# Context cross-attention, router and gated mixture of self-attention experts

A Trainium2 kernel in raw Bass, and a series of changes to it. Each change is traced through the code, then its result is given.

The kernel first loops over batches: normalisation, windowed cross-attention to the context, a tanh update of `acc`, and router logits, then picks two experts per token. It next runs every expert on every batch as one unit u, adding the gated attention output to `acc`. TensorE projects, packs and multiplies. ScalarE takes exponentials and empties some PSUM banks; VectorE adds biases, takes maxima and normalises; GpSimd splits fp32 queries and keys into bf16 parts; the sync engine issues the DMAs. Beyond each engine's program order, order comes from hand-counted semaphores: the shared banks `psM` have written and freed counts, `Step` makes an engine wait for its own instruction, and each row of negated maxima reaches `Qp` by a DMA counted on `mrow_in`.

## The inputs

The reference program's inputs, by name, type and shape:

~~~text
x: float32 [8, 256, 256]
ctx_1024: float32 [8, 77, 256]
condB_pt: float32 [8]
_lenS2: int32 [8]
L0_xcond_W_a: float32 [256, 256]
L0_xcond_W_c: float32 [256, 512]
L0_ffn_rW1: float32 [128, 256]
L0_ffn_rb1: float32 [128]
L0_ffn_ln_g: float32 [128]
L0_ffn_ln_b: float32 [128]
L0_ffn_rW2: float32 [8, 128]
L0_ffn_rb2: float32 [8]
L0_ffn_qW: float32 [8, 256, 256]
L0_ffn_qb: float32 [8, 256]
L0_ffn_kW: float32 [8, 256, 256]
L0_ffn_kb: float32 [8, 256]
L0_ffn_vW: float32 [8, 256, 256]
L0_ffn_vb: float32 [8, 256]
L0_ffn_oW: float32 [8, 256, 256]
L0_ffn_ob: float32 [8, 256]
~~~

## The kernel

This version passes the check below.

~~~python
from contextlib import ExitStack
import concourse.bass as bass
from concourse import mybir
ALU = mybir.AluOpType
ACT = mybir.ActivationFunctionType
AX = mybir.AxisListType
F32 = mybir.dt.float32
BF16 = mybir.dt.bfloat16
I32 = mybir.dt.int32
class Step:
    def __init__(self, eng, sem):
        self.eng, self.sem, self.done = eng, sem, 0
    def begin(self, turn, per):
        self.turn, self.per, self.local = turn, per, 0
    def __call__(self, ins, apart=None):
        self.local += 1
        ins.then_inc(self.sem, 1)
        self.eng.wait_ge(self.sem, self.turn * self.per + (self.done + self.local))
        if apart:
            apart(self.eng)
    def end(self, turns):
        assert self.local == self.per, self.local
        self.done += turns * self.per
def pixart_block(nc, x, ctx_e, ctx_t, p_t, src_len, waT, wcT, rw1T, rb1, ln_g, ln_b, rw2T, rb2,
                 qwT, qb, kwT, kb, vwT, vb, owT, ob, out):
    B, S, E = x.shape
    L = ctx_e.shape[1]
    NE = qwT.shape[0]
    R = rw1T.shape[1]
    H = 16
    D = E // H
    P = 128
    TT = S // P
    KT = E // P
    NT = B * TT
    G = 4
    NG = H // G
    V1 = D + 1
    KR = 6 * D
    KM = KR + 2
    SCALE = float(D) ** -0.5
    WINDOW, DEV_POW, NEG, EPS = 16.0, 128.0, 1e9, 1e-5
    assert TT == 2 and KT == 2 and NG == 4 and E == H * D and NE % 2 == 0 and R == P
    NJ = NE // 2
    SLOTS = [(0, 0), (1, 0), (0, 1), (1, 1), (0, 2), (2, 0)]
    with ExitStack() as st:
        def sb(name, shape, dt=F32):
            return st.enter_context(nc.sbuf_tensor(name, shape, dt))
        def psum(name):
            return st.enter_context(nc.psum_tensor(name, [P, 512], F32))
        def sem(name):
            return st.enter_context(nc.semaphore(name))
        acc = sb("acc", [P, NT, E])
        xT = sb("xT", [P, B, KT, S])
        gates = sb("gates", [P, NE * NT])
        ident = sb("ident", [P, P])
        ident_bf = sb("ident_bf", [P, P], BF16)
        enc = sb("enc", [L, E])
        encT = sb("encT", [P, KT, B * L])
        wa = sb("wa", [P, KT, E])
        wc = sb("wc", [P, 2 * KT, E])
        waenc = sb("waenc", [P, KT, B * L])
        pt = sb("pt", [P, B])
        len_i = sb("len_i", [P, B], I32)
        len_f = sb("len_f", [P, B])
        w_start = sb("w_start", [P, B])
        w_end = sb("w_end", [P, B])
        idx = sb("idx", [P, L])
        keep = sb("keep", [P, B, L])
        keep2 = sb("keep2", [P, B, L])
        fill = sb("fill", [P, B, L])
        gauss = sb("gauss", [P, B, L])
        rw1 = sb("rw1", [P, KT, R])
        rw2 = sb("rw2", [R, NE])
        rb1_b = sb("rb1_b", [P, R])
        lng_b = sb("lng_b", [P, R])
        lnb_b = sb("lnb_b", [P, R])
        rb2_b = sb("rb2_b", [P, NE])
        obr = sb("obr", [NE, E])
        mhalf = sb("mhalf", [P, TT])
        carry = sb("carry", [P, 16])
        stats = sb("stats", [P, TT, 6])
        mv = sb("mv", [P, TT, 2])
        veps = sb("veps", [P, TT])
        rstd = sb("rstd", [P, TT])
        hn = sb("hn", [P, TT, E])
        hnT = sb("hnT", [P, KT, S])
        sc = sb("sc", [P, TT, L])
        smx = sb("smx", [P, TT])
        ssum = sb("ssum", [P, TT])
        al = sb("al", [P, TT, L])
        alT = sb("alT", [L, S])
        cxT = sb("cxT", [P, KT, S])
        th = sb("th", [P, TT, E])
        rh = sb("rh", [P, TT, R])
        rhT = sb("rhT", [P, S])
        lg = sb("lg", [P, NT, NE])
        rank = sb("rank", [P, NE])
        pr = sb("pr", [P, NT, NE])
        pr2 = sb("pr2", [P, NT, NE])
        eq = sb("eq", [P, NT, NE])
        oh1 = sb("oh1", [P, NT, NE])
        oh2 = sb("oh2", [P, NT, NE])
        r1 = sb("r1", [P, NT])
        r2 = sb("r2", [P, NT])
        r3 = sb("r3", [P, NT])
        gt = sb("gt", [P, NT, NE])
        gT = sb("gT", [NE, NT, P])
        xs = [sb(f"xs{p}", [P, KT, S]) for p in range(2)]
        wqkv = [sb(f"wqkv{p}", [P, 3, KT, E]) for p in range(2)]
        bqkv = [sb(f"bqkv{p}", [P, 3, E]) for p in range(2)]
        wo = [sb(f"wo{p}", [P, KT, E]) for p in range(2)]
        q32 = sb("q32", [P, TT * H, D])
        k32 = sb("k32", [P, TT * H, D])
        res = sb("res", [P, TT * H, D])
        qpack = sb("qpack", [P, TT * H, KR], BF16)
        kpack = sb("kpack", [P, TT * H, KM], BF16)
        Qp = [sb(f"Qp{p}", [KM, H, S], BF16) for p in range(2)]
        Kp = [sb(f"Kp{p}", [KM, H, S], BF16) for p in range(2)]
        vaug = [sb(f"vaug{p}", [P, TT, H, V1]) for p in range(2)]
        negm = [sb(f"negm{p}", [P, TT, G]) for p in range(2)]
        mhl = [sb(f"mhl{p}", [P, TT, 2 * G], BF16) for p in range(2)]
        mT = [sb(f"mT{p}", [2 * G, S], BF16) for p in range(2)]
        NP_ = 4
        pexp = [sb(f"pexp{n}", [P, TT, S]) for n in range(NP_)]
        oun = sb("oun", [P, NG, S])
        rcp = sb("rcp", [P, TT, H])
        rgt = sb("rgt", [P, TT, H])
        onm = sb("onm", [P, TT, H, D])
        onT = sb("onT", [P, KT, S])
        NS = 3
        S_BANK, BACK = (0, 1, 2, 1), (4, 2, 4, 2)
        psS = [psum(f"psS{n}") for n in range(NS)]
        psT = [psum(f"psT{n}") for n in range(2)]
        psV = psum("psV")
        psM = [psum("psA"), psum("psB")]
        x_in, const_in, bc_in, enc_in = sem("x_in"), sem("const_in"), sem("bc_in"), sem("enc_in")
        w_in, wo_in, mrow_in, stored = sem("w_in"), sem("wo_in"), sem("mrow_in"), sem("stored")
        xs_in = [sem(f"xs_in{p}") for p in range(2)]
        ident_made, iota_made, pool_step = sem("ident_made"), sem("iota_made"), sem("pool_step")
        dve_step = sem("dve_step")
        masks_made, gauss_arg, gauss_made = sem("masks_made"), sem("gauss_arg"), sem("gauss_made")
        waenc_ps, waenc_made = sem("waenc_ps"), sem("waenc_made")
        var_made, rstd_made = sem("var_made"), sem("rstd_made")
        hn_made, hnT_ps, hnT_made = sem("hn_made"), sem("hnT_ps"), sem("hnT_made")
        score_ps, smax_made, sexp_made = sem("score_ps"), sem("smax_made"), sem("sexp_made")
        al_made, alT_ps, alT_made = sem("al_made"), sem("alT_ps"), sem("alT_made")
        cx_ps, cx_made, co_ps, tanh_made = sem("cx_ps"), sem("cx_made"), sem("co_ps"), sem("tanh_made")
        rh_ps, rh_made, rhT_ps, rhT_made, lg_ps = (sem("rh_ps"), sem("rh_made"), sem("rhT_ps"),
                                                   sem("rhT_made"), sem("lg_ps"))
        lsub_made, lexp_made, gt_made, gT_ps, gT_made, ob_ps, ob_added = (
            sem("lsub_made"), sem("lexp_made"), sem("gt_made"), sem("gT_ps"), sem("gT_made"),
            sem("ob_ps"), sem("ob_added"))
        xT_kept = sem("xT_kept")
        s_ps, max_made, t_ps, exp_made = sem("s_ps"), sem("max_made"), sem("t_ps"), sem("exp_made")
        pv_ps, oun_made = sem("pv_ps"), sem("oun_made")
        misc_ps = [sem("miscA_ps"), sem("miscB_ps")]
        misc_free = [sem("miscA_free"), sem("miscB_free")]
        mhl_made = sem("mhl_made")
        split_made = sem("split_made")
        ROW = [("v", 0, 0), ("m", 1, 1),
               ("m", 2, 0), ("k", 0, 1), ("q", 0, 0), ("k", 1, 1), ("q", 1, 0),
               ("m", 3, 1), ("k", 2, 0), ("q", 2, 1), ("k", 3, 0), ("q", 3, 1),
               ("m", 0, 0), ("pq", 0, 1), ("pk", 0, 0), ("t1", 0, 1), ("t1", 1, 0), ("t2", 0, 1), ("o", 0, 0)]
        AHEAD = {"pq": 2, "pk": 2, "v": 1, "k": 1, "q": 1}
        BEFORE = ([("pq", 0, -2), ("pk", 0, -2), ("v", 0, -1)]
                  + [(w, g, -1) for g in range(NG) for w in "kq"] + [("pq", 0, -1), ("pk", 0, -1), ("m", 0, -1)])
        bank_of = {(w, g): b for w, g, b in ROW}
        order_of = {(w, g): [e[:2] for e in ROW if e[2] == b].index((w, g)) for w, g, b in ROW}
        per_row = [sum(b == n for _, _, b in ROW) for n in range(2)]
        use_before, used = {}, [0, 0]
        for w, g, row in BEFORE:
            use_before[(w, g, row)] = used[bank_of[(w, g)]]
            used[bank_of[(w, g)]] += 1
        def use(what, g, u):
            row = u - (1 if what == "m" and g == 0 else AHEAD.get(what, 0))
            b = bank_of[(what, g)]
            if isinstance(row, int) and row < 0:
                return b, use_before[(what, g, row)]
            return b, row * per_row[b] + (used[b] + order_of[(what, g)])
        def bank_written(eng, what, g, u):
            b, n = use(what, g, u)
            eng.wait_ge(misc_ps[b], n + 1)
            return psM[b], misc_free[b]
        def open_bank(pe, what, g, u):
            b, n = use(what, g, u)
            if not (isinstance(n, int) and n == 0):
                pe.wait_ge(misc_free[b], n)
            return psM[b], misc_ps[b]
        def emptied(eng, what, g, u):
            b, n = use(what, g, u)
            eng.wait_ge(misc_free[b], n + 1)
        S_AHEAD = [(2, 0), (3, 0), (0, 1), (1, 1)]
        block = st.enter_context(nc.Block())
        carried = [0]
        def apart(eng):
            carried[0] += 1
            c = carried[0] % 8
            if eng.engine == nc.vector.engine:
                eng.memset(carry[:, c:c + 1], 0.0)
            else:
                eng.tensor_tensor(carry[:, 8 + c:9 + c], mhalf[:, 0:1], mhalf[:, 0:1], ALU.mult)
        @block.sync
        def _(sp):
            sp.dma_start(acc[:], x.rearrange("b (t p) e -> p (b t) e", p=P)).then_inc(x_in, 16)
            sp.dma_start(pt[:], p_t.partition_broadcast(P)).then_inc(bc_in, 16)
            sp.dma_start(len_i[:], src_len.partition_broadcast(P)).then_inc(bc_in, 16)
            for dst, src in ((encT, ctx_t.rearrange("(k p) n -> p k n", p=P)),
                             (wa, waT.rearrange("(k p) n -> p k n", p=P)),
                             (wc, wcT.rearrange("(k p) n -> p k n", p=P)),
                             (rw1, rw1T.rearrange("(k p) n -> p k n", p=P)),
                             (rw2, rw2T), (obr, ob),
                             (rb1_b, rb1.partition_broadcast(P)), (lng_b, ln_g.partition_broadcast(P)),
                             (lnb_b, ln_b.partition_broadcast(P)), (rb2_b, rb2.partition_broadcast(P))):
                sp.dma_start(dst[:], src).then_inc(const_in, 16)
            sp.dma_start(enc[:], ctx_e[0]).then_inc(enc_in, 16)
            with sp.Fori(1, B) as b:
                sp.wait_ge(cx_ps, b)
                sp.dma_start(enc[:], ctx_e[b]).then_inc(enc_in, 16)
            loads = [0]
            def load_qkv(p, jo):
                e = 2 * jo + p
                for n, (w, bias) in enumerate(((qwT, qb), (kwT, kb), (vwT, vb))):
                    sp.dma_start(wqkv[p][:, n], w[e].rearrange("(k p) o -> p k o", p=P)).then_inc(w_in, 16)
                    sp.dma_start(bqkv[p][:, n], bias[e].partition_broadcast(P)).then_inc(w_in, 16)
                loads[0] += 6 * 16
                sp.wait_ge(w_in, loads[0])
            def load_o(p, jo):
                sp.dma_start(wo[p][:], owT[2 * jo + p].rearrange("(k p) o -> p k o", p=P)).then_inc(wo_in, 16)
            def load_x(p, b):
                sp.dma_start(xs[p][:], xT[:, b]).then_inc(xs_in[p], 16)
            def send_max(p, g, u):
                emptied(sp, "m", g, u)
                n = 4 * u + g
                if not (isinstance(n, int) and n == 0):
                    sp.wait_ge(mrow_in, 16 * n)
                sp.dma_start(Qp[p][KR:KM, G * g:G * g + G, :], mT[g % 2][:]).then_inc(mrow_in, 16)
            for p in range(2):
                load_qkv(p, 0)
                load_o(p, 0)
            sp.wait_ge(wo_in, 32)
            sp.wait_ge(xT_kept, B)
            load_x(0, 0)
            load_x(1, 0)
            send_max(0, 0, 0)
            def row(jo, b, p):
                u = 2 * b + (2 * B * jo + p)
                send_max(p, 1, u)
                last = isinstance(b, int) and b == B - 1
                if last and jo + 1 < NJ:
                    load_qkv(p, jo + 1)
                load_x(p, 0 if last else b + 1)
                send_max(p, 2, u)
                send_max(p, 3, u)
                send_max(1 - p, 0, u + 1)
            for jo in range(NJ):
                for p in range(2):
                    row(jo, 0, p)
                with sp.Fori(1, B - 1) as b:
                    for p in range(2):
                        row(jo, b, p)
                for p in range(2):
                    row(jo, B - 1, p)
                    if jo + 1 < NJ:
                        bank, n = use("o", 0, 2 * B * (jo + 1) - 2 + p)
                        sp.wait_ge(misc_ps[bank], n + 1)
                        load_o(p, jo + 1)
                        if p == 1:
                            sp.wait_ge(wo_in, 32 * (jo + 2))
            emptied(sp, "o", 0, NE * B - 1)
            sp.dma_start(out.rearrange("b (t p) e -> p (b t) e", p=P), acc[:]).then_inc(stored, 16)
            sp.wait_ge(stored, 16)
            for p in range(2):
                sp.wait_ge(xs_in[p], 8 * NE * B + 16)
            sp.wait_ge(mrow_in, 16 * (4 * NE * B + 1))
        @block.gpsimd
        def _(pool):
            own = Step(pool, pool_step)
            own.begin(0, 3)
            own(pool.memset(ident[:], 0.0))
            own(pool.affine_select(out=ident[:], in_=ident[:], compare_op=ALU.not_equal, fill=1.0, base=0,
                                   pattern=[[-1, P]], channel_multiplier=1))
            pool.tensor_copy(ident_bf[:], ident[:]).then_inc(ident_made, 1)
            pool.iota(idx[:], pattern=[[1, L]], base=0, channel_multiplier=0,
                      allow_small_or_imprecise_dtypes=True).then_inc(iota_made, 1)
            pool.iota(rank[:], pattern=[[-1, NE]], base=NE, channel_multiplier=0,
                      allow_small_or_imprecise_dtypes=True).then_inc(iota_made, 1)
            pool.memset(kpack[:, :, KR:KM], 1.0)
            for p in range(2):
                pool.memset(vaug[p][:, :, :, D:V1], 1.0)
            own(pool.memset(mhalf[:], -0.5))
            own.end(1)
            with pool.Fori(0, B) as b:
                for n in range(3):
                    pool.wait_ge(var_made, 3 * b + (n + 1))
                    pool.tensor_tensor(rstd[:], veps[:], mhalf[:], ALU.pow).then_inc(rstd_made, 1)
                    if n == 1:
                        pool.wait_ge(hnT_made, 2 * b + 2)
                        apart(pool)
                        pool.tensor_copy(xT[:, b], hnT[:]).then_inc(xT_kept, 1)
            def slots(pack, which, m):
                at = [n for n, s in enumerate(SLOTS) if s[which] == m]
                if len(at) == 3 and at[1] - at[0] != at[2] - at[1]:
                    groups = [at[:2], at[2:]]
                else:
                    groups = [at]
                for g in groups:
                    step = D * (g[1] - g[0]) if len(g) > 1 else D
                    v = pack[:, :, D * g[0]:D * g[0] + D] if len(g) == 1 else \
                        pack[:, :, D * g[0]:D * g[0] + step * len(g)].rearrange(
                            "p n (c r) -> p n c r", c=len(g))[:, :, :, 0:D] \
                        if D * g[0] + step * len(g) <= pack.shape[2] else None
                    assert v is not None
                    yield v, len(g)
            def split(x32, pack, which, u, n, steps):
                emptied(pool, ("pq", "pk")[n], 0, u)
                apart(pool)
                last = None
                for m in range(3):
                    first = True
                    for v, k in slots(pack, which, m):
                        src = (x32 if m == 0 else res)[:]
                        if m == 2:
                            lead = pack[:, :, lead_col:lead_col + D]
                            last = pool.tensor_tensor(v, res[:], lead, ALU.subtract)
                        else:
                            if k > 1:
                                src = src.unsqueeze(2).to_broadcast([P, TT * H, k, D])
                            last = pool.tensor_copy(v, src)
                            if first:
                                steps(last, apart)
                                first = False
                    if m < 2:
                        lead_col = D * [i for i, s in enumerate(SLOTS) if s[which] == m][0]
                    if m == 0:
                        steps(pool.tensor_tensor(res[:], x32[:], pack[:, :, lead_col:lead_col + D], ALU.subtract),
                              apart)
                last.then_inc(split_made, 1)
            def unit(u, turn):
                own.begin(turn, 6)
                split(q32, qpack, 1, u, 0, own)
                split(k32, kpack, 0, u, 1, own)
            for u in range(2):
                unit(u, 0)
                own.end(1)
            with pool.Fori(0, NE * B) as i:
                unit(i + 2, i)
            own.end(NE * B)
        @block.tensor
        def _(pe):
            pe.wait_ge(ident_made, 1)
            pe.wait_ge(const_in, 16 * 10)
            half = B * L // 2
            for m in range(KT):
                for c in range(2):
                    for k in range(KT):
                        mm = pe.matmul(psS[0][:, 0:half] if (m, c) == (0, 0) else
                                       [psS[1], psS[2], psT[0]][2 * m + c - 1][:, 0:half],
                                       wa[:, k, m * P:m * P + P], encT[:, k, c * half:c * half + half],
                                       start=(k == 0), stop=(k == KT - 1))
                    mm.then_inc(waenc_ps, 1)
            pe.wait_ge(waenc_made, 4)
            with pe.Fori(0, B) as b:
                def turn(ps):
                    for k in range(KT):
                        for t in range(TT):
                            mm = pe.transpose(ps[:, k * S + t * P:k * S + t * P + P],
                                              hn[:, t, k * P:k * P + P], ident[:])
                    mm.then_inc(hnT_ps, 1)
                pe.wait_ge(hn_made, 2 * b + 1)
                turn(psS[0])
                pe.wait_ge(hnT_made, 2 * b + 1)
                for t in range(TT):
                    for k in range(KT):
                        mm = pe.matmul(psS[1][:, t * L:t * L + L], hnT[:, k, t * P:t * P + P],
                                       waenc[:, k, bass.ds(b * L, L)], start=(k == 0), stop=(k == KT - 1))
                mm.then_inc(score_ps, 1)
                pe.wait_ge(al_made, b + 1)
                for t in range(TT):
                    mm = pe.transpose(psS[2][0:L, t * P:t * P + P], al[:, t, :], ident[:])
                mm.then_inc(alT_ps, 1)
                pe.wait_ge(alT_made, b + 1)
                pe.wait_ge(enc_in, 16 * b + 16)
                for k in range(KT):
                    mm = pe.matmul(psT[0][:, k * S:k * S + S], enc[:, k * P:k * P + P], alT[:],
                                   start=True, stop=True)
                mm.then_inc(cx_ps, 1)
                pe.wait_ge(cx_made, b + 1)
                for t in range(TT):
                    for k in range(2 * KT):
                        src = cxT if k < KT else hnT
                        mm = pe.matmul(psT[1][:, t * E:t * E + E], src[:, k % KT, t * P:t * P + P], wc[:, k, :],
                                       start=(k == 0), stop=(k == 2 * KT - 1))
                mm.then_inc(co_ps, 1)
                pe.wait_ge(hn_made, 2 * b + 2)
                turn(psS[0])
                pe.wait_ge(hnT_made, 2 * b + 2)
                for t in range(TT):
                    for k in range(KT):
                        mm = pe.matmul(psS[1][:, t * R:t * R + R], hnT[:, k, t * P:t * P + P], rw1[:, k, :],
                                       start=(k == 0), stop=(k == KT - 1))
                mm.then_inc(rh_ps, 1)
                pe.wait_ge(rh_made, b + 1)
                for t in range(TT):
                    mm = pe.transpose(psS[2][:, t * P:t * P + P], rh[:, t, :], ident[:])
                mm.then_inc(rhT_ps, 1)
                pe.wait_ge(rhT_made, b + 1)
                for t in range(TT):
                    mm = pe.matmul(psV[:, t * NE:t * NE + NE], rhT[:, t * P:t * P + P], rw2[:],
                                   start=True, stop=True)
                mm.then_inc(lg_ps, 1)
            pe.wait_ge(gt_made, 1)
            banks = [psS[0], psS[1], psS[2], psT[0]]
            for t in range(NT):
                mm = pe.transpose(banks[t // 4][0:NE, (t % 4) * P:(t % 4) * P + P], gt[:, t, :], ident[:])
            mm.then_inc(gT_ps, 1)
            pe.wait_ge(gT_made, 1)
            for b in range(B):
                if b > 1:
                    pe.wait_ge(ob_added, b - 1)
                for t in range(TT):
                    mm = pe.matmul(psM[b % 2][:, t * E:t * E + E], gT[:, TT * b + t, :], obr[:],
                                   start=True, stop=True)
                mm.then_inc(ob_ps, 1)
            pe.wait_ge(ob_added, B)
            def project(what, n, p, u):
                ps, written = open_bank(pe, what, 0, u)
                for t in range(TT):
                    for k in range(KT):
                        mm = pe.matmul(ps[:, t * E:t * E + E], xs[p][:, k, t * P:t * P + P], wqkv[p][:, n, k, :],
                                       start=(k == 0), stop=(k == KT - 1))
                mm.then_inc(written, 1)
            def pack(what, g, u):
                src, rows = (kpack, KM) if what == "k" else (qpack, KR)
                pe.wait_ge(split_made, 2 * u + (2 if what == "k" else 1))
                ps, written = open_bank(pe, what, g, u)
                for h in range(G):
                    for t in range(TT):
                        c = h * S + t * P
                        mm = pe.transpose(ps[:].bitcast(BF16)[0:rows, c:c + P], src[:, t * H + G * g + h, :],
                                          ident_bf[:])
                mm.then_inc(written, 1)
            def turn_max(g, u):
                pe.wait_ge(mhl_made, 4 * u + g + 1)
                ps, written = open_bank(pe, "m", g, u)
                for t in range(TT):
                    mm = pe.transpose(ps[:].bitcast(BF16)[0:2 * G, t * P:t * P + P], mhl[g % 2][:, t, :], ident_bf[:])
                mm.then_inc(written, 1)
            def scores(p, g, j, u):
                h = G * g + j
                if j == 0 and g < 2:
                    emptied(pe, "k", g, u)
                    emptied(pe, "q", g, u)
                n = H * u + h
                back = BACK[j]
                if not (isinstance(n, int) and n < back):
                    pe.wait_ge(max_made, n - back + 1)
                for t in range(TT):
                    mm = pe.matmul(psS[S_BANK[j]][:, t * S:t * S + S], Qp[p][0:KR, h, t * P:t * P + P],
                                   Kp[p][0:KR, h, :], start=True, stop=True)
                mm.then_inc(s_ps, 1)
            def scores_T(p, h, u):
                for k in range(TT):
                    mm = pe.matmul(psT[h % 2][:, k * S:k * S + S], Kp[p][0:KM, h, k * P:k * P + P],
                                   Qp[p][0:KM, h, :], start=True, stop=True)
                mm.then_inc(t_ps, 1)
            def values(p, h, u):
                g, j = h // G, h % G
                if j == 0 and g > 0:
                    pe.wait_ge(oun_made, 4 * u + g)
                pe.wait_ge(exp_made, 16 * u + h + 1)
                for k in range(TT):
                    mm = pe.matmul(psV[32 * j:32 * j + V1, (g % 2) * S:(g % 2) * S + S],
                                   vaug[p][:, k, h, :], pexp[h % NP_][:, k, :],
                                   start=(k == 0), stop=(k == TT - 1))
                if j == G - 1:
                    mm.then_inc(pv_ps, 1)
            pe.wait_ge(xs_in[0], 16)
            project("pq", 0, 0, 0)
            project("pk", 1, 0, 0)
            project("v", 2, 0, 0)
            for g in range(NG):
                pack("k", g, 0)
                pack("q", g, 0)
            pe.wait_ge(xs_in[1], 16)
            project("pq", 0, 1, 1)
            project("pk", 1, 1, 1)
            for j in range(G):
                scores(0, 0, j, 0)
            turn_max(0, 0)
            for j in range(G):
                scores(0, 1, j, 0)
            def row(u, p):
                for g in range(NG):
                    sg, du = S_AHEAD[g]
                    su, spar = u + du, (p + du) % 2
                    pe.wait_ge(mrow_in, 64 * u + 16 * (g + 1))
                    for j in range(G):
                        scores(spar, sg, j, su)
                        h = G * g + j
                        scores_T(p, h, u)
                        if j > 0:
                            values(p, h - 1, u)
                        if j == 1:
                            mg, md = [(1, 0), (2, 0), (3, 0), (0, 1)][g]
                            turn_max(mg, u + md)
                        if j == 2:
                            if g == 0:
                                project("v", 2, 1 - p, u + 1)
                            elif g == 3:
                                pe.wait_ge(xs_in[p], 8 * (u - p) + 32)
                                project("pq", 0, p, u + 2)
                            else:
                                pack("k", 2 * g - 2, u + 1)
                                pack("q", 2 * g - 2, u + 1)
                    if g == 3:
                        project("pk", 1, p, u + 2)
                    elif g > 0:
                        pack("k", 2 * g - 1, u + 1)
                        pack("q", 2 * g - 1, u + 1)
                    values(p, G * g + G - 1, u)
                pe.wait_ge(oun_made, 4 * u + 4)
                for t in range(TT):
                    ps, written = open_bank(pe, "t1", t, u)
                    for g in range(NG):
                        mm = pe.transpose(ps[:, g * P:g * P + P], oun[:, g, t * P:t * P + P], ident[:])
                    mm.then_inc(written, 1)
                emptied(pe, "t1", 0, u)
                emptied(pe, "t1", 1, u)
                ps, written = open_bank(pe, "t2", 0, u)
                for k in range(KT):
                    for t in range(TT):
                        mm = pe.transpose(ps[:, k * S + t * P:k * S + t * P + P],
                                          onm[:, t, k * H // KT:(k + 1) * H // KT, :].rearrange("p h d -> p (h d)"),
                                          ident[:])
                mm.then_inc(written, 1)
                emptied(pe, "t2", 0, u)
                ps, written = open_bank(pe, "o", 0, u)
                for t in range(TT):
                    for k in range(KT):
                        mm = pe.matmul(ps[:, t * E:t * E + E], onT[:, k, t * P:t * P + P], wo[p][:, k, :],
                                       start=(k == 0), stop=(k == KT - 1))
                mm.then_inc(written, 1)
            with pe.Fori(0, NE * B // 2) as i:
                for p in range(2):
                    row(2 * i + p, p)
        @block.scalar
        def _(act):
            act.wait_ge(gauss_arg, 1)
            act.activation(gauss[:], gauss[:], ACT.Exp, scale=-1.0 / DEV_POW).then_inc(gauss_made, 1)
            half = B * L // 2
            for n in range(4):
                act.wait_ge(waenc_ps, n + 1)
                src = [psS[0], psS[1], psS[2], psT[0]][n]
                act.activation(waenc[:, n // 2, (n % 2) * half:(n % 2) * half + half], src[:, 0:half],
                               ACT.Copy).then_inc(waenc_made, 1)
            with act.Fori(0, B) as b:
                act.wait_ge(hnT_ps, 2 * b + 1)
                act.activation(hnT[:].rearrange("p k s -> p (k s)"), psS[0][:], ACT.Copy).then_inc(hnT_made, 1)
                act.wait_ge(smax_made, b + 1)
                for t in range(TT):
                    ins = act.activation(sc[:, t, :], sc[:, t, :], ACT.Exp, bias=smx[:, t:t + 1],
                                         accum_out=ssum[:, t:t + 1])
                    ins.then_inc(sexp_made, 1)
                act.wait_ge(alT_ps, b + 1)
                act.activation(alT[:], psS[2][0:L, 0:S], ACT.Copy).then_inc(alT_made, 1)
                act.wait_ge(cx_ps, b + 1)
                act.activation(cxT[:].rearrange("p k s -> p (k s)"), psT[0][:], ACT.Copy).then_inc(cx_made, 1)
                act.wait_ge(co_ps, b + 1)
                act.activation(th[:].rearrange("p k s -> p (k s)"), psT[1][:], ACT.Tanh).then_inc(tanh_made, 1)
                act.wait_ge(hnT_ps, 2 * b + 2)
                act.activation(hnT[:].rearrange("p k s -> p (k s)"), psS[0][:], ACT.Copy).then_inc(hnT_made, 1)
                act.wait_ge(rhT_ps, b + 1)
                act.activation(rhT[:], psS[2][:, 0:S], ACT.Copy).then_inc(rhT_made, 1)
            act.wait_ge(lsub_made, 1)
            act.activation(pr[:], lg[:], ACT.Exp).then_inc(lexp_made, 1)
            act.wait_ge(gT_ps, 1)
            for n in range(4):
                last = act.activation(gT[:, 4 * n:4 * n + 4, :].rearrange("p a b -> p (a b)"),
                                      [psS[0], psS[1], psS[2], psT[0]][n][0:NE, :], ACT.Copy)
            last.then_inc(gT_made, 1)
            def keep_q(p, g, u):
                ps, free = bank_written(act, "q", g, u)
                act.activation(Qp[p][0:KR, G * g:G * g + G, :].rearrange("p h s -> p (h s)"),
                               ps[:].bitcast(BF16)[0:KR, :], ACT.Copy).then_inc(free, 1)
            def keep_max(g, u):
                ps, free = bank_written(act, "m", g, u)
                act.activation(mT[g % 2][:], ps[:].bitcast(BF16)[0:2 * G, 0:S], ACT.Copy).then_inc(free, 1)
            for g in range(NG):
                keep_q(0, g, 0)
            keep_max(0, 0)
            def row(u, p):
                for g in range(NG):
                    for j in range(G):
                        h = G * g + j
                        act.wait_ge(t_ps, 16 * u + h + 1)
                        n = 16 * u + h
                        act.activation(pexp[h % NP_][:].rearrange("p k s -> p (k s)"), psT[h % 2][:],
                                       ACT.Exp, scale=SCALE).then_inc(exp_made, 1)
                        if j == 1:
                            mg, md = [(1, 0), (2, 0), (3, 0), (0, 1)][g]
                            keep_max(mg, u + md)
                        if j == 2 and g in (1, 2):
                            keep_q(1 - p, 2 * g - 2, u + 1)
                    if g in (1, 2):
                        keep_q(1 - p, 2 * g - 1, u + 1)
                    act.wait_ge(pv_ps, 4 * u + g + 1)
                    act.activation(oun[:, g, :], psV[:, (g % 2) * S:(g % 2) * S + S], ACT.Copy).then_inc(oun_made, 1)
                ps, free = bank_written(act, "t2", 0, u)
                act.activation(onT[:].rearrange("p k s -> p (k s)"), ps[:], ACT.Copy).then_inc(free, 1)
            with act.Fori(0, NE * B // 2) as i:
                for p in range(2):
                    row(2 * i + p, p)
        @block.vector
        def _(dve):
            own = Step(dve, dve_step)
            own.begin(0, 8)
            dve.memset(psV[:], 0.0)
            dve.wait_ge(iota_made, 2)
            dve.wait_ge(bc_in, 32)
            own(dve.tensor_scalar(w_start[:], pt[:], -WINDOW, 0.0, ALU.add, ALU.max))
            own(dve.tensor_scalar(w_end[:], pt[:], WINDOW, None, ALU.add))
            own(dve.tensor_copy(len_f[:], len_i[:]))
            own(dve.tensor_tensor(w_end[:], w_end[:], len_f[:], ALU.min))
            idx_b = idx[:].unsqueeze(1).to_broadcast([P, B, L])
            def per_batch(a):
                return a[:].unsqueeze(2).to_broadcast([P, B, L])
            own(dve.tensor_tensor(keep[:], idx_b, per_batch(w_start), ALU.is_ge))
            own(dve.tensor_tensor(keep2[:], idx_b, per_batch(w_end), ALU.is_le))
            own(dve.tensor_tensor(keep[:], keep[:], keep2[:], ALU.mult))
            dve.tensor_scalar(fill[:], keep[:], NEG, -NEG, ALU.mult, ALU.add)
            own(dve.tensor_tensor(gauss[:], idx_b, per_batch(pt), ALU.subtract))
            dve.tensor_tensor(gauss[:], gauss[:], gauss[:], ALU.mult).then_inc(gauss_arg, 1)
            own.end(1)
            dve.wait_ge(gauss_made, 1)
            dve.wait_ge(x_in, 16)
            dve.wait_ge(const_in, 160)
            def stats_of(tiles, n, b):
                for t in range(TT):
                    last = dve.bn_stats(stats[:, t, :], tiles[t])
                own(last, apart)
                for t in range(TT):
                    last = dve.bn_aggr(mv[:, t, :], stats[:, t, :])
                own(last)
                dve.tensor_scalar(veps[:], mv[:, :, 1], EPS, None, ALU.add).then_inc(var_made, 1)
                dve.wait_ge(rstd_made, 3 * b + (n + 1))
            def normalise(dst, tiles):
                for t in range(TT):
                    last = dve.tensor_scalar(dst[:, t, :], tiles[t], mv[:, t, 0:1], rstd[:, t:t + 1],
                                             ALU.subtract, ALU.mult)
                return last
            with dve.Fori(0, B) as b:
                own.begin(b, 16)
                tiles = [acc[:, TT * b + t, :] for t in range(TT)]
                stats_of(tiles, 0, b)
                normalise(hn, tiles).then_inc(hn_made, 1)
                dve.wait_ge(score_ps, b + 1)
                kb_ = keep[:, bass.ds(b, 1), :].to_broadcast([P, TT, L])
                fb_ = fill[:, bass.ds(b, 1), :].to_broadcast([P, TT, L])
                own(dve.tensor_tensor(sc[:], psS[1][:, 0:TT * L].rearrange("p (t l) -> p t l", t=TT), kb_, ALU.mult))
                own(dve.tensor_tensor(sc[:], sc[:], fb_, ALU.add))
                dve.tensor_reduce(smx[:], sc[:], AX.X, ALU.max, negate=True).then_inc(smax_made, 1)
                dve.wait_ge(sexp_made, TT * b + TT)
                own(dve.reciprocal(ssum[:], ssum[:]))
                own(dve.tensor_tensor(sc[:], sc[:], ssum[:].unsqueeze(2).to_broadcast([P, TT, L]), ALU.mult))
                dve.tensor_tensor(al[:], sc[:], gauss[:, bass.ds(b, 1), :].to_broadcast([P, TT, L]),
                                  ALU.mult).then_inc(al_made, 1)
                dve.wait_ge(tanh_made, b + 1)
                own(dve.tensor_tensor(acc[:, bass.ds(TT * b, TT), :], acc[:, bass.ds(TT * b, TT), :], th[:], ALU.add),
                    apart)
                stats_of(tiles, 1, b)
                normalise(hn, tiles).then_inc(hn_made, 1)
                dve.wait_ge(rh_ps, b + 1)
                rtiles = [rh[:, t, :] for t in range(TT)]
                own(dve.tensor_tensor(rh[:], psS[1][:, 0:TT * R].rearrange("p (t r) -> p t r", t=TT),
                                      rb1_b[:].unsqueeze(1).to_broadcast([P, TT, R]), ALU.add))
                stats_of(rtiles, 2, b)
                own(normalise(rh, rtiles))
                own(dve.tensor_tensor(rh[:], rh[:], lng_b[:].unsqueeze(1).to_broadcast([P, TT, R]), ALU.mult))
                own(dve.tensor_tensor(rh[:], rh[:], lnb_b[:].unsqueeze(1).to_broadcast([P, TT, R]), ALU.add))
                dve.tensor_scalar(rh[:], rh[:], 0.0, None, ALU.max).then_inc(rh_made, 1)
                dve.wait_ge(lg_ps, b + 1)
                own(dve.tensor_tensor(lg[:, bass.ds(TT * b, TT), :],
                                      psV[:, 0:TT * NE].rearrange("p (t e) -> p t e", t=TT),
                                      rb2_b[:].unsqueeze(1).to_broadcast([P, TT, NE]), ALU.add))
            own.end(B)
            def per_token(a):
                return a[:].unsqueeze(2).to_broadcast([P, NT, NE])
            rank_b = rank[:].unsqueeze(1).to_broadcast([P, NT, NE])
            own.begin(0, 18)
            own(dve.tensor_reduce(r1[:], lg[:], AX.X, ALU.max))
            dve.tensor_tensor(lg[:], lg[:], per_token(r1), ALU.subtract).then_inc(lsub_made, 1)
            dve.wait_ge(lexp_made, 1)
            own(dve.reduce_sum(r2[:], pr[:], AX.X))
            own(dve.reciprocal(r2[:], r2[:]))
            own(dve.tensor_tensor(pr[:], pr[:], per_token(r2), ALU.mult))
            def pick(src, top, one_hot):
                own(dve.tensor_reduce(top[:], src[:], AX.X, ALU.max))
                own(dve.tensor_tensor(eq[:], src[:], per_token(top), ALU.is_equal))
                own(dve.tensor_tensor(eq[:], eq[:], rank_b, ALU.mult))
                own(dve.tensor_reduce(r3[:], eq[:], AX.X, ALU.max))
                own(dve.tensor_tensor(one_hot[:], eq[:], per_token(r3), ALU.is_equal))
            pick(pr, r1, oh1)
            own(dve.scalar_tensor_tensor(pr2[:].rearrange("p a b -> p (a b)"), oh1[:].rearrange("p a b -> p (a b)"),
                                         -2.0, pr[:].rearrange("p a b -> p (a b)"), ALU.mult, ALU.add))
            pick(pr2, r2, oh2)
            own(dve.tensor_tensor(r1[:], r1[:], r2[:], ALU.add))
            own(dve.reciprocal(r1[:], r1[:]))
            own(dve.tensor_tensor(oh1[:], oh1[:], oh2[:], ALU.add))
            own.end(1)
            own.begin(0, 2)
            own(dve.tensor_tensor(oh1[:], oh1[:], pr[:], ALU.mult))
            dve.tensor_tensor(gt[:], oh1[:], per_token(r1), ALU.mult).then_inc(gt_made, 1)
            dve.wait_ge(gt_made, 1)
            own(dve.tensor_copy(gates[:].rearrange("p (e t) -> p t e", e=NE), gt[:]))
            own.end(1)
            for b in range(B):
                dve.wait_ge(ob_ps, b + 1)
                a = acc[:, TT * b:TT * b + TT, :]
                dve.tensor_tensor(a, a, psM[b % 2][:].rearrange("p (t e) -> p t e", t=TT),
                                  ALU.add).then_inc(ob_added, 1)
            def keep_32(what, n, dst, p, u):
                ps, free = bank_written(dve, what, 0, u)
                if not (isinstance(u, int) and u == 0):
                    dve.wait_ge(split_made, 2 * u)
                dve.tensor_tensor(dst[:].rearrange("p (t h) d -> p t (h d)", t=TT),
                                  ps[:].rearrange("p (t e) -> p t e", t=TT),
                                  bqkv[p][:, n, :].unsqueeze(1).to_broadcast([P, TT, E]),
                                  ALU.add).then_inc(free, 1)
            def keep_v(p, u):
                ps, free = bank_written(dve, "v", 0, u)
                dve.tensor_tensor(vaug[p][:, :, :, 0:D], ps[:].rearrange("p (t h d) -> p t h d", t=TT, h=H),
                                  bqkv[p][:, 2, :].rearrange("p (h d) -> p h d", h=H).unsqueeze(1)
                                  .to_broadcast([P, TT, H, D]), ALU.add).then_inc(free, 1)
            def keep_k(p, g, u):
                ps, free = bank_written(dve, "k", g, u)
                dve.tensor_copy(Kp[p][0:KM, G * g:G * g + G, :].rearrange("p h s -> p (h s)"),
                                ps[:].bitcast(BF16)[0:KM, :]).then_inc(free, 1)
            def head_max(g, j, u):
                dve.wait_ge(s_ps, 16 * u + G * g + j + 1)
                dve.tensor_reduce(negm[g % 2][:, :, j], psS[S_BANK[j]][:].rearrange("p (t s) -> p t s", t=TT), AX.X,
                                  ALU.max, negate=True).then_inc(max_made, 1)
            def split_max(g, u):
                dve.wait_ge(max_made, 16 * u + G * g + G)
                own(dve.tensor_copy(mhl[g % 2][:, :, 0:G], negm[g % 2][:]))
                dve.tensor_tensor(mhl[g % 2][:, :, G:2 * G], negm[g % 2][:], mhl[g % 2][:, :, 0:G],
                                  ALU.subtract).then_inc(mhl_made, 1)
            own.begin(0, 2)
            keep_32("pq", 0, q32, 0, 0)
            keep_32("pk", 1, k32, 0, 0)
            keep_v(0, 0)
            for g in range(NG):
                keep_k(0, g, 0)
            keep_32("pq", 0, q32, 1, 1)
            keep_32("pk", 1, k32, 1, 1)
            for g in range(2):
                for j in range(G):
                    head_max(g, j, 0)
                split_max(g, 0)
            own.end(1)
            def row(u, p, e, tile):
                for g in range(NG):
                    sg, du = S_AHEAD[g]
                    for j in range(G):
                        head_max(sg, j, u + du)
                        if j == 2:
                            if g == 0:
                                keep_v(1 - p, u + 1)
                            elif g == 3:
                                keep_32("pq", 0, q32, p, u + 2)
                            else:
                                keep_k(1 - p, 2 * g - 2, u + 1)
                    split_max(sg, u + du)
                    if g == 3:
                        keep_32("pk", 1, k32, p, u + 2)
                    elif g > 0:
                        keep_k(1 - p, 2 * g - 1, u + 1)
                for t in range(TT):
                    ps, free = bank_written(dve, "t1", t, u)
                    heads = ps[:].rearrange("p (h c) -> p h c", h=H)
                    own(dve.reciprocal(rcp[:, t, :], heads[:, :, D]))
                    own(dve.tensor_scalar(rgt[:, t, :], rcp[:, t, :], gates[:, bass.ds(e * NT + tile + t, 1)], None, ALU.mult))
                    dve.tensor_tensor(onm[:, t], heads[:, :, 0:D],
                                      rgt[:, t, :].unsqueeze(2).to_broadcast([P, H, D]), ALU.mult).then_inc(free, 1)
                ps, free = bank_written(dve, "o", 0, u)
                a = acc[:, bass.ds(tile, TT), :]
                dve.tensor_tensor(a, a, ps[:].rearrange("p (t e) -> p t e", t=TT), ALU.add).then_inc(free, 1)
            with dve.Fori(0, NJ) as jo:
                with dve.Fori(0, B) as b:
                    own.begin(jo * B + b, 2 * (NG + 2 * TT))
                    for p in range(2):
                        row(2 * B * jo + 2 * b + p, p, 2 * jo + p, TT * b)
            own.end(NJ * B)
def kernel(**inputs):
    import numpy as np
    import concourse.bacc as bacc
    from concourse.bass_utils import run_bass_kernel_spmd
    def turned(a):
        return np.ascontiguousarray(np.swapaxes(a, -1, -2))
    i = {k: np.asarray(v) for k, v in inputs.items()}
    f = {n: i["L0_ffn_" + n] for n in ("rW1", "rb1", "ln_g", "ln_b", "rW2", "rb2", "qW", "qb", "kW", "kb",
                                       "vW", "vb", "oW", "ob")}
    ctx = i["ctx_1024"]
    arrays = {
        "x": i["x"], "ctx_e": ctx,
        "ctx_t": np.ascontiguousarray(ctx.transpose(2, 0, 1).reshape(ctx.shape[2], -1)),
        "p_t": i["condB_pt"], "src_len": i["_lenS2"],
        "waT": turned(i["L0_xcond_W_a"]), "wcT": turned(i["L0_xcond_W_c"]),
        "rw1T": turned(f["rW1"]), "rb1": f["rb1"], "ln_g": f["ln_g"], "ln_b": f["ln_b"],
        "rw2T": turned(f["rW2"]), "rb2": f["rb2"],
        "qwT": turned(f["qW"]), "qb": f["qb"], "kwT": turned(f["kW"]), "kb": f["kb"],
        "vwT": turned(f["vW"]), "vb": f["vb"], "owT": turned(f["oW"]), "ob": f["ob"],
    }
    nc = bacc.Bacc("TRN2", target_bir_lowering=False, num_devices=1)
    args = {n: nc.dram_tensor("in_" + n, a.shape, mybir.dt.from_np(a.dtype), kind="ExternalInput").ap()
            for n, a in arrays.items()}
    out = nc.dram_tensor("out_0", i["x"].shape, F32, kind="ExternalOutput").ap()
    pixart_block(nc, out=out, **args)
    r = run_bass_kernel_spmd(nc, [{"in_" + n: np.ascontiguousarray(a) for n, a in arrays.items()}], core_ids=[0])
    return r.results[0]["out_0"]
~~~

## The check

Each version is built for the chip and then run in the instruction-level simulator with its race detector on. The run must end, and the outputs must be finite and agree with the reference within bounds. A version can fail by a data race (a PSUM bank conflict among them), a semaphore race, a deadlock, NaN or inf, wrong values, a read of memory that it has not written, or a refusal by the build. The simulator fills memory that was never written with NaN and refuses most reads of bytes that still belong to an earlier tile.

## Change 1, to the kernel above

~~~diff
--- before.py
+++ after.py
@@ -78,7 +78,7 @@
         rb2_b = sb("rb2_b", [P, NE])
         obr = sb("obr", [NE, E])
         mhalf = sb("mhalf", [P, TT])
-        carry = sb("carry", [P, 16])
+        carry = sb("carry", [P, 2])
         stats = sb("stats", [P, TT, 6])
         mv = sb("mv", [P, TT, 2])
         veps = sb("veps", [P, TT])
@@ -135,8 +135,7 @@
         psV = psum("psV")
         psM = [psum("psA"), psum("psB")]
         x_in, const_in, bc_in, enc_in = sem("x_in"), sem("const_in"), sem("bc_in"), sem("enc_in")
-        w_in, wo_in, mrow_in, stored = sem("w_in"), sem("wo_in"), sem("mrow_in"), sem("stored")
-        xs_in = [sem(f"xs_in{p}") for p in range(2)]
+        w_in, wo_in, xs_in, mrow_in, stored = sem("w_in"), sem("wo_in"), sem("xs_in"), sem("mrow_in"), sem("stored")
         ident_made, iota_made, pool_step = sem("ident_made"), sem("iota_made"), sem("pool_step")
         dve_step = sem("dve_step")
         masks_made, gauss_arg, gauss_made = sem("masks_made"), sem("gauss_arg"), sem("gauss_made")
@@ -192,14 +191,11 @@
             eng.wait_ge(misc_free[b], n + 1)
         S_AHEAD = [(2, 0), (3, 0), (0, 1), (1, 1)]
         block = st.enter_context(nc.Block())
-        carried = [0]
         def apart(eng):
-            carried[0] += 1
-            c = carried[0] % 8
-            if eng.engine == nc.vector.engine:
-                eng.memset(carry[:, c:c + 1], 0.0)
+            if eng is nc.vector or eng.engine == nc.vector.engine:
+                eng.memset(carry[:, 0:1], 0.0)
             else:
-                eng.tensor_tensor(carry[:, 8 + c:9 + c], mhalf[:, 0:1], mhalf[:, 0:1], ALU.mult)
+                eng.tensor_tensor(carry[:, 1:2], mhalf[:, 0:1], mhalf[:, 0:1], ALU.mult)
         @block.sync
         def _(sp):
             sp.dma_start(acc[:], x.rearrange("b (t p) e -> p (b t) e", p=P)).then_inc(x_in, 16)
@@ -213,8 +209,8 @@
                              (rb1_b, rb1.partition_broadcast(P)), (lng_b, ln_g.partition_broadcast(P)),
                              (lnb_b, ln_b.partition_broadcast(P)), (rb2_b, rb2.partition_broadcast(P))):
                 sp.dma_start(dst[:], src).then_inc(const_in, 16)
-            sp.dma_start(enc[:], ctx_e[0]).then_inc(enc_in, 16)
-            with sp.Fori(1, B) as b:
+            with sp.Fori(0, B) as b:
+                sp.wait_ge(x_in, 16)
                 sp.wait_ge(cx_ps, b)
                 sp.dma_start(enc[:], ctx_e[b]).then_inc(enc_in, 16)
             loads = [0]
@@ -228,12 +224,9 @@
             def load_o(p, jo):
                 sp.dma_start(wo[p][:], owT[2 * jo + p].rearrange("(k p) o -> p k o", p=P)).then_inc(wo_in, 16)
             def load_x(p, b):
-                sp.dma_start(xs[p][:], xT[:, b]).then_inc(xs_in[p], 16)
+                sp.dma_start(xs[p][:], xT[:, b]).then_inc(xs_in, 16)
             def send_max(p, g, u):
                 emptied(sp, "m", g, u)
-                n = 4 * u + g
-                if not (isinstance(n, int) and n == 0):
-                    sp.wait_ge(mrow_in, 16 * n)
                 sp.dma_start(Qp[p][KR:KM, G * g:G * g + G, :], mT[g % 2][:]).then_inc(mrow_in, 16)
             for p in range(2):
                 load_qkv(p, 0)
@@ -251,6 +244,8 @@
                     load_qkv(p, jo + 1)
                 load_x(p, 0 if last else b + 1)
                 send_max(p, 2, u)
+                if isinstance(b, int) and b == 0 and p == 1 and jo > 0:
+                    sp.wait_ge(wo_in, 32 * (jo + 1))
                 send_max(p, 3, u)
                 send_max(1 - p, 0, u + 1)
             for jo in range(NJ):
@@ -266,12 +261,11 @@
                         sp.wait_ge(misc_ps[bank], n + 1)
                         load_o(p, jo + 1)
                         if p == 1:
-                            sp.wait_ge(wo_in, 32 * (jo + 2))
+                            sp.wait_ge(wo_in, 32 * (jo + 1) + 16)
             emptied(sp, "o", 0, NE * B - 1)
             sp.dma_start(out.rearrange("b (t p) e -> p (b t) e", p=P), acc[:]).then_inc(stored, 16)
             sp.wait_ge(stored, 16)
-            for p in range(2):
-                sp.wait_ge(xs_in[p], 8 * NE * B + 16)
+            sp.wait_ge(xs_in, 16 * (NE * B + 2))
             sp.wait_ge(mrow_in, 16 * (4 * NE * B + 1))
         @block.gpsimd
         def _(pool):
@@ -466,8 +460,9 @@
                 mm.then_inc(t_ps, 1)
             def values(p, h, u):
                 g, j = h // G, h % G
-                if j == 0 and g > 0:
-                    pe.wait_ge(oun_made, 4 * u + g)
+                n = 4 * u + g
+                if j == 0 and not (isinstance(n, int) and n == 0):
+                    pe.wait_ge(oun_made, n)
                 pe.wait_ge(exp_made, 16 * u + h + 1)
                 for k in range(TT):
                     mm = pe.matmul(psV[32 * j:32 * j + V1, (g % 2) * S:(g % 2) * S + S],
@@ -475,14 +470,14 @@
                                    start=(k == 0), stop=(k == TT - 1))
                 if j == G - 1:
                     mm.then_inc(pv_ps, 1)
-            pe.wait_ge(xs_in[0], 16)
+            pe.wait_ge(xs_in, 16)
             project("pq", 0, 0, 0)
             project("pk", 1, 0, 0)
             project("v", 2, 0, 0)
             for g in range(NG):
                 pack("k", g, 0)
                 pack("q", g, 0)
-            pe.wait_ge(xs_in[1], 16)
+            pe.wait_ge(xs_in, 32)
             project("pq", 0, 1, 1)
             project("pk", 1, 1, 1)
             for j in range(G):
@@ -508,7 +503,7 @@
                             if g == 0:
                                 project("v", 2, 1 - p, u + 1)
                             elif g == 3:
-                                pe.wait_ge(xs_in[p], 8 * (u - p) + 32)
+                                pe.wait_ge(xs_in, 16 * (u + 3))
                                 project("pq", 0, p, u + 2)
                             else:
                                 pack("k", 2 * g - 2, u + 1)
@@ -556,6 +551,7 @@
                                ACT.Copy).then_inc(waenc_made, 1)
             with act.Fori(0, B) as b:
                 act.wait_ge(hnT_ps, 2 * b + 1)
+                act.wait_ge(xT_kept, b)
                 act.activation(hnT[:].rearrange("p k s -> p (k s)"), psS[0][:], ACT.Copy).then_inc(hnT_made, 1)
                 act.wait_ge(smax_made, b + 1)
                 for t in range(TT):
@@ -585,6 +581,9 @@
                                ps[:].bitcast(BF16)[0:KR, :], ACT.Copy).then_inc(free, 1)
             def keep_max(g, u):
                 ps, free = bank_written(act, "m", g, u)
+                n = 4 * u + g
+                if not (isinstance(n, int) and n < 2):
+                    act.wait_ge(mrow_in, 16 * (n - 1))
                 act.activation(mT[g % 2][:], ps[:].bitcast(BF16)[0:2 * G, 0:S], ACT.Copy).then_inc(free, 1)
             for g in range(NG):
                 keep_q(0, g, 0)
~~~

The change merges the two xs_in semaphores into one, moves the mrow_in wait from send_max to keep_max, gives apart fixed carry columns, and revises the waits around enc, wo, oun and hnT. Two things are to be checked: whether each xs_in threshold proves that the xs buffer about to be read has landed, and whether each mrow_in threshold proves that the particular mT transfer has finished.

`load_x(0, 0)` and `load_x(1, 0)` stand on consecutive lines with no wait between them, and each adds 16 to the single `xs_in`. TensorE passes `pe.wait_ge(xs_in, 16)` and then reads `xs[0]` in `project("pq", 0, 0, 0)`. The Trainium skill, page "DMA: Bandwidth & Descriptors", states that a 128-partition transfer posts its 16 as single increments from 16 engines that finish independently, and that two transfers in flight on one semaphore fill each other's count. Nine increments from the first and seven from the second make 16 while part of `xs[0]` is missing. The threshold proves neither load, so TensorE's first wait on `xs_in` is a semaphore race.

`send_max` now waits only in `emptied(sp, "m", g, u)`. TensorE still waits for `mrow_in` at 16 * n before `turn_max` n, and both the write of that `mT` row and transfer n follow it. Transfers 0 to n - 1 have therefore landed before transfer n is issued, one transfer is in flight at a time, and 16 * (n - 1) proves that transfer n - 2 has left `mT[g % 2]`. The moved wait is not a fault.

Verdict: it fails with a semaphore race.

Result: the version failed with a semaphore race.

~~~text
SemaphoreRace: PE (I-842) waits for semaphore $106 xs_in >= 16, which can be met by SP (I-97) (incremented it to 16) and also by SP (I-98) (incremented it to 32): on hardware the wait may pass after either.
~~~

## Change 2, to the kernel above

~~~diff
--- before.py
+++ after.py
@@ -213,8 +213,8 @@
                              (rb1_b, rb1.partition_broadcast(P)), (lng_b, ln_g.partition_broadcast(P)),
                              (lnb_b, ln_b.partition_broadcast(P)), (rb2_b, rb2.partition_broadcast(P))):
                 sp.dma_start(dst[:], src).then_inc(const_in, 16)
-            sp.dma_start(enc[:], ctx_e[0]).then_inc(enc_in, 16)
-            with sp.Fori(1, B) as b:
+            with sp.Fori(0, B) as b:
+                sp.wait_ge(x_in, 16)
                 sp.wait_ge(cx_ps, b)
                 sp.dma_start(enc[:], ctx_e[b]).then_inc(enc_in, 16)
             loads = [0]
@@ -466,8 +466,9 @@
                 mm.then_inc(t_ps, 1)
             def values(p, h, u):
                 g, j = h // G, h % G
-                if j == 0 and g > 0:
-                    pe.wait_ge(oun_made, 4 * u + g)
+                n = 4 * u + g
+                if j == 0 and not (isinstance(n, int) and n == 0):
+                    pe.wait_ge(oun_made, n)
                 pe.wait_ge(exp_made, 16 * u + h + 1)
                 for k in range(TT):
                     mm = pe.matmul(psV[32 * j:32 * j + V1, (g % 2) * S:(g % 2) * S + S],
@@ -556,6 +557,7 @@
                                ACT.Copy).then_inc(waenc_made, 1)
             with act.Fori(0, B) as b:
                 act.wait_ge(hnT_ps, 2 * b + 1)
+                act.wait_ge(xT_kept, b)
                 act.activation(hnT[:].rearrange("p k s -> p (k s)"), psS[0][:], ACT.Copy).then_inc(hnT_made, 1)
                 act.wait_ge(smax_made, b + 1)
                 for t in range(TT):
~~~

The change folds the first enc load into a loop over all batches with an x_in wait, extends the oun_made wait in values to group 0, and makes ScalarE wait on xT_kept before writing hnT. Two things are to be checked: whether each enc load starts only after the previous batch's matmuls have read enc, and whether every xT_kept count can be reached before ScalarE needs it.

TensorE reads `enc` in two matmuls per batch, and the second carries `mm.then_inc(cx_ps, 1)`. The Trainium skill, page "TensorE: Matmul & The Clock Gate", states that matmuls complete in program order, so `cx_ps` at b means that batches 0 to b - 1 have read `enc`. The sync engine waits for that count before load b. On turn 0 the count 0 holds at once, and `x_in` gets its 16 from the queue's first DMA, which waits for nothing.

ScalarE needs `xT_kept` at b before its first `hnT` write of batch b. GpSimd raises it to b with the copy of batch b - 1, after `var_made` 3 * b - 1 and `hnT_made` 2 * b. Both counts come from batch b - 1, whose second `hnT` write is already behind ScalarE. Nothing from batch b is needed, so no circle forms.

Group 0 in `values` now waits for `oun_made` at 4 * u. TensorE passed that same count at the end of row u - 1, in `pe.wait_ge(oun_made, 4 * u + 4)`, and in unit 0 the count is 0.

Verdict: it passes the check.

Result: the version passed the check.

## Change 3, on top of change 2

~~~diff
--- before.py
+++ after.py
@@ -192,14 +192,11 @@
             eng.wait_ge(misc_free[b], n + 1)
         S_AHEAD = [(2, 0), (3, 0), (0, 1), (1, 1)]
         block = st.enter_context(nc.Block())
-        carried = [0]
         def apart(eng):
-            carried[0] += 1
-            c = carried[0] % 8
-            if eng.engine == nc.vector.engine:
-                eng.memset(carry[:, c:c + 1], 0.0)
+            if eng is nc.vector or eng.engine == nc.vector.engine:
+                eng.memset(carry[:, 0:1], 0.0)
             else:
-                eng.tensor_tensor(carry[:, 8 + c:9 + c], mhalf[:, 0:1], mhalf[:, 0:1], ALU.mult)
+                eng.tensor_tensor(carry[:, 1:2], mhalf[:, 0:1], mhalf[:, 0:1], ALU.mult)
         @block.sync
         def _(sp):
             sp.dma_start(acc[:], x.rearrange("b (t p) e -> p (b t) e", p=P)).then_inc(x_in, 16)
@@ -587,6 +584,9 @@
                                ps[:].bitcast(BF16)[0:KR, :], ACT.Copy).then_inc(free, 1)
             def keep_max(g, u):
                 ps, free = bank_written(act, "m", g, u)
+                n = 4 * u + g
+                if not (isinstance(n, int) and n < 2):
+                    act.wait_ge(mrow_in, 16 * (n - 1))
                 act.activation(mT[g % 2][:], ps[:].bitcast(BF16)[0:2 * G, 0:S], ACT.Copy).then_inc(free, 1)
             for g in range(NG):
                 keep_q(0, g, 0)
~~~

The change makes apart write one fixed carry column per engine instead of rotating through eight, and adds a wait on mrow_in in keep_max before mT is written. Two things are to be checked: whether successive apart writes to the same carry column are ordered on each engine, and whether the mrow_in count in keep_max covers the last read of mT[g % 2] and can always be reached.

Each VectorE `apart` runs inside an `own` step that first waits for an instruction issued after the previous `apart`, so column 0 is ordered. GpSimd writes column 1 four times per `split`: at the top and after each of three steps. In unit 0 the `q32` split's steps wait for `pool_step` 4, 5 and 6, and the fourth write follows the wait for 6. Only the m = 2 subtract follows it there, raising `split_made`, on which GpSimd never waits.

The `k32` split then waits for `misc_free[0]` at 1, which VectorE raises in unit 0 without waiting for any split, and writes column 1 again. GpSimd issues it with the fourth write of the `q32` split unproven. The two writes of `carry` are unordered: a data race. Both store the same product and nothing reads `carry`, so a chip's outputs would be unharmed.

`send_max` waits for 16 * n before transfer n, so 16 * (n - 1) proves transfer n - 2, the last reader of `mT[g % 2]`. TensorE passes 16 * n before the matching `turn_max`, so the count is reached.

Verdict: it fails with a data race.

Result: the version failed with a data race.

~~~text
RaceCondition: Single-core race (core 0)
WRITE(carry) without proper synchronization with prior op WRITE(carry) which is Pool instruction #62, but this WRITE is only synchronized with Pool instructions through #61.
Prior Instruction I-859 :  PL TensorTensor wait:S[pool_step]>=6 out=[dt.float32@carry_set+1:[[16, 128], [1, 1]]] in=[dt.float32@mhalf_set:[[2, 128], [1, 1]], dt.float32@mhalf_set:[[2, 128], [1, 1]]] op=AluOpType.mult 
Current Instruction I-862 :  PL TensorTensor wait:S[miscA_free]>=1 out=[dt.float32@carry_set+1:[[16, 128], [1, 1]]] in=[dt.float32@mhalf_set:[[2, 128], [1, 1]], dt.float32@mhalf_set:[[2, 128], [1, 1]]] op=AluOpType.mult 
~~~

## Change 4, on top of change 2

~~~diff
--- before.py
+++ after.py
@@ -296,7 +296,7 @@
                     pool.tensor_tensor(rstd[:], veps[:], mhalf[:], ALU.pow).then_inc(rstd_made, 1)
                     if n == 1:
                         pool.wait_ge(hnT_made, 2 * b + 2)
-                        apart(pool)
+                        pool.wait_ge(ident_made, 1)
                         pool.tensor_copy(xT[:, b], hnT[:]).then_inc(xT_kept, 1)
             def slots(pack, which, m):
                 at = [n for n, s in enumerate(SLOTS) if s[which] == m]
@@ -314,7 +314,7 @@
                     yield v, len(g)
             def split(x32, pack, which, u, n, steps):
                 emptied(pool, ("pq", "pk")[n], 0, u)
-                apart(pool)
+                pool.wait_ge(ident_made, 1)
                 last = None
                 for m in range(3):
                     first = True
@@ -328,8 +328,9 @@
                                 src = src.unsqueeze(2).to_broadcast([P, TT * H, k, D])
                             last = pool.tensor_copy(v, src)
                             if first:
-                                steps(last, apart)
-                                first = False
+                                steps(last)
+                                pool.wait_ge(ident_made, 1)
+                        first = False
                     if m < 2:
                         lead_col = D * [i for i, s in enumerate(SLOTS) if s[which] == m][0]
                     if m == 0:
@@ -587,6 +588,9 @@
                                ps[:].bitcast(BF16)[0:KR, :], ACT.Copy).then_inc(free, 1)
             def keep_max(g, u):
                 ps, free = bank_written(act, "m", g, u)
+                n = 4 * u + g
+                if not (isinstance(n, int) and n < 2):
+                    act.wait_ge(mrow_in, 16 * (n - 1))
                 act.activation(mT[g % 2][:], ps[:].bitcast(BF16)[0:2 * G, 0:S], ACT.Copy).then_inc(free, 1)
             for g in range(NG):
                 keep_q(0, g, 0)
~~~

The change replaces all of GpSimd's apart calls but the one behind the subtract with waits on ident_made, moves the first = False line in split, and adds a wait on mrow_in in keep_max. Two things are to be checked: whether the waits alone order GpSimd's accesses to hnT, q32, k32, res and the pack buffers, and whether the mrow_in count in keep_max covers the last read of mT[g % 2] and can be reached.

GpSimd reads `hnT` after `hnT_made` 2 * b + 2, and ScalarE's next write waits for `xT_kept` at b + 1. It reads `q32` and `k32` after `emptied`, and VectorE refills them for unit u after `split_made` 2 * u. The first m = 0 copy, the subtract into `res` and the m = 1 copy are each waited for through `pool_step`: three steps per split, six per unit, as `own.begin(turn, 6)` demands. Moving `first = False` keeps one copy step for m = 0 and one for m = 1. Each core runs its instructions in FIFO order, so the `k32` split's first step also covers the last `q32`-split read of `res`. TensorE issues "pq" and "pk" for a unit after all transposes of the previous unit's packs, so the emptied banks free `qpack` and `kpack`. The removed calls wrote only `carry`. The one left, behind the subtract, writes it after `pool_step` waits on steps issued since its previous write.

`send_max` waits for 16 * n before transfer n, leaving one in flight, so 16 * (n - 1) proves transfer n - 2, the last reader of `mT[g % 2]`. In each row TensorE passes `mrow_in` at 16 * n before the `turn_max` that `keep_max` n awaits, so the count is already there.

Verdict: it passes the check.

Result: the version passed the check.

## Change 5, to the kernel above

This one passes the check and is taken as given; later changes start from it.

~~~diff
--- before.py
+++ after.py
@@ -213,8 +213,8 @@
                              (rb1_b, rb1.partition_broadcast(P)), (lng_b, ln_g.partition_broadcast(P)),
                              (lnb_b, ln_b.partition_broadcast(P)), (rb2_b, rb2.partition_broadcast(P))):
                 sp.dma_start(dst[:], src).then_inc(const_in, 16)
-            sp.dma_start(enc[:], ctx_e[0]).then_inc(enc_in, 16)
-            with sp.Fori(1, B) as b:
+            with sp.Fori(0, B) as b:
+                sp.wait_ge(x_in, 16)
                 sp.wait_ge(cx_ps, b)
                 sp.dma_start(enc[:], ctx_e[b]).then_inc(enc_in, 16)
             loads = [0]
~~~

## Change 6, on top of change 5

~~~diff
--- before.py
+++ after.py
@@ -78,7 +78,7 @@
         rb2_b = sb("rb2_b", [P, NE])
         obr = sb("obr", [NE, E])
         mhalf = sb("mhalf", [P, TT])
-        carry = sb("carry", [P, 16])
+        carry = sb("carry", [P, 2])
         stats = sb("stats", [P, TT, 6])
         mv = sb("mv", [P, TT, 2])
         veps = sb("veps", [P, TT])
@@ -192,14 +192,11 @@
             eng.wait_ge(misc_free[b], n + 1)
         S_AHEAD = [(2, 0), (3, 0), (0, 1), (1, 1)]
         block = st.enter_context(nc.Block())
-        carried = [0]
         def apart(eng):
-            carried[0] += 1
-            c = carried[0] % 8
-            if eng.engine == nc.vector.engine:
-                eng.memset(carry[:, c:c + 1], 0.0)
+            if eng is nc.vector or eng.engine == nc.vector.engine:
+                eng.memset(carry[:, 0:1], 0.0)
             else:
-                eng.tensor_tensor(carry[:, 8 + c:9 + c], mhalf[:, 0:1], mhalf[:, 0:1], ALU.mult)
+                eng.tensor_tensor(carry[:, 1:2], mhalf[:, 0:1], mhalf[:, 0:1], ALU.mult)
         @block.sync
         def _(sp):
             sp.dma_start(acc[:], x.rearrange("b (t p) e -> p (b t) e", p=P)).then_inc(x_in, 16)
@@ -556,6 +553,7 @@
                                ACT.Copy).then_inc(waenc_made, 1)
             with act.Fori(0, B) as b:
                 act.wait_ge(hnT_ps, 2 * b + 1)
+                act.wait_ge(xT_kept, b)
                 act.activation(hnT[:].rearrange("p k s -> p (k s)"), psS[0][:], ACT.Copy).then_inc(hnT_made, 1)
                 act.wait_ge(smax_made, b + 1)
                 for t in range(TT):
@@ -585,6 +583,9 @@
                                ps[:].bitcast(BF16)[0:KR, :], ACT.Copy).then_inc(free, 1)
             def keep_max(g, u):
                 ps, free = bank_written(act, "m", g, u)
+                n = 4 * u + g
+                if not (isinstance(n, int) and n < 2):
+                    act.wait_ge(mrow_in, 16 * (n - 1))
                 act.activation(mT[g % 2][:], ps[:].bitcast(BF16)[0:2 * G, 0:S], ACT.Copy).then_inc(free, 1)
             for g in range(NG):
                 keep_q(0, g, 0)
~~~

The change shrinks carry to two columns, one per engine using apart, makes ScalarE wait on xT_kept before writing hnT, and adds an mrow_in wait in keep_max. Two things are to be checked: whether successive apart writes to the same carry column are ordered on each engine, and whether the mrow_in count in keep_max covers the last read of mT[g % 2] and can always be reached.

Column 0 of `carry` belongs to VectorE, which calls `apart` four times per batch, each time after an `own` wait on an instruction issued behind the preceding write. Column 1 belongs to GpSimd. Within a `split`, its second to fourth writes follow `pool_step` waits on instructions issued behind the write before, so they are ordered.

Between the two splits of a unit this chain is missing. In unit 0 the `q32` split's fourth write comes after `pool_step` reaches 6. The subtract behind it raises `split_made`, which GpSimd does not await. The `k32` split opens with `emptied`, satisfied by VectorE's unit-0 `keep_32`, which awaits no split, and `apart` writes column 1 again with the fourth write unproven. That is a data race on `carry`. Both writes store `mhalf` times itself and no line reads the column, so only the check's rule is broken and a chip's results would stand.

In `keep_max`, 16 * (n - 1) covers transfer n - 2, the previous reader of `mT[g % 2]`, because `send_max` keeps one transfer in flight. TensorE passes 16 * n before that row's `turn_max`, so the count is reachable.

Verdict: it fails with a data race.

Result: the version failed with a data race.

~~~text
RaceCondition: Single-core race (core 0)
WRITE(carry) without proper synchronization with prior op WRITE(carry) which is Pool instruction #62, but this WRITE is only synchronized with Pool instructions through #61.
Prior Instruction I-859 :  PL TensorTensor wait:S[pool_step]>=6 out=[dt.float32@carry_set+1:[[2, 128], [1, 1]]] in=[dt.float32@mhalf_set:[[2, 128], [1, 1]], dt.float32@mhalf_set:[[2, 128], [1, 1]]] op=AluOpType.mult 
Current Instruction I-862 :  PL TensorTensor wait:S[miscA_free]>=1 out=[dt.float32@carry_set+1:[[2, 128], [1, 1]]] in=[dt.float32@mhalf_set:[[2, 128], [1, 1]], dt.float32@mhalf_set:[[2, 128], [1, 1]]] op=AluOpType.mult 
~~~
